# A change to a kernel

A Trainium2 kernel in raw Bass. Each change is traced through the code before it is run; then its result is given, and at the end why.

## The inputs

From the reference program:

~~~python
kernel_name = 'mk_flamingo_gated_d2_seqx_r8_f4e8b2'
~~~

The reference program's inputs, by name, type and shape:

~~~text
x: float32 [4, 256, 256]
ctx_2048: float32 [4, 256, 256]
mask_BxS2_bk0: bool [4, 256]
g_xattn: float32 [2]
g_ffn: float32 [2]
L0_ffn_gate_w: float32 [256, 8]
L0_ffn_w1: float32 [8, 256, 896]
L0_ffn_w2: float32 [8, 896, 256]
L0_ffn_w3: float32 [8, 256, 896]
L1_xattn_norm_w: float32 [256]
L1_xattn_wq: float32 [256, 256]
L1_xattn_wk: float32 [256, 256]
L1_xattn_wv: float32 [256, 256]
L1_xattn_wo: float32 [256, 256]
L1_xattn_wg: float32 [256, 256]
L1_ffn_A: float32 [64, 16, 256]
L1_ffn_B: float32 [64, 256, 16]
L1_ffn_W: float32 [256, 256]
L1_ffn_bias: float32 [256]
~~~

## The kernel

This version passes the check below. Parts that the changes do not touch are left out, as marked.

~~~python
from contextlib import ExitStack
import concourse.bass as bass
from concourse import mybir
from concourse.alu_op_type import AluOpType as ALU
ACT = mybir.ActivationFunctionType
F32 = mybir.dt.float32
F32R = mybir.dt.float32r
BF16 = mybir.dt.bfloat16
I32 = mybir.dt.int32
U32 = mybir.dt.uint32
U8 = mybir.dt.uint8
AX_X = mybir.AxisListType.X
RMAX = bass.bass_isa.ReduceOp.max
P = 128
B, S, D = 4, 256, 256
T = B * S // P
TB = S // P
KD = D // P
FP8_MAX, ACT_EPS, W_EPS = 448.0, 1e-4, 1e-6
LN_EPS, RMS_EPS = 1e-5, 1e-6
E_N, M_F, TOPK = 8, 896, 2
MH = M_F // 2
JF = M_F // P
# ... lines 24 to 33 left out
FIRST, OTHERS = range(TB), range(TB, T)
CHUNKS = [range(0, 2), range(2, 4), range(4, 8)]
X2_BANK = [6, 2]
X3_BANK, Q_BANK = [0, 2, 0], [4, 6, 2]
WE = 2 * KD * M_F + JF * D
WP = WE // W_PIECES
RAW, SLOTS_T = 3, 4
# ... lines 41 to 43 left out
NH, HD = 16, 16
ATT_SCALE = HD ** -0.5
HC = 4
NC = NH // HC
NP = NH // 2
Q_PART = (0, 0, 1)
# ... lines 50 to 54 left out
NA, NR, RTOP = 64, 16, 4
AR = NA * NR
JA = AR // P
def column(e, c):
    return 2 * e + c if c < 2 else 2 * E_N + e
# ... lines 60 to 71 stand in the diff
    out = a["out"]
    ctx = ExitStack()
    with ctx:
        def sb(name, shape, dt=F32):
            return ctx.enter_context(nc.sbuf_tensor(name, shape, dt))
        def sem(name):
            return ctx.enter_context(nc.semaphore(name))
# ... lines 79 to 82 left out
        W = sb("W", [P, E_N * WE])
        SCR_at = nc.sbuf_base
        SCR = sb("SCR", [P, 4608])
        assert SCR_at == W_at + 4 * E_N * WE and nc.sbuf_base == SCR_at + 4 * 4608
        def float32r(name, at, n):
            return nc.alloc_sbuf_tensor_at(name, [P, n], F32R, offset=W_at + 4 * at)
        ident = sb("ident", [P, P])
# ... lines 90 to 102 left out
        PS = ctx.enter_context(nc.psum_tensor("PS", [P, 8 * BANK], F32))
        psum = [PS[:, i * BANK:(i + 1) * BANK] for i in range(8)]
        psbf = [x.bitcast(BF16) for x in psum]
        at = [0]
# ... lines 107 to 166 left out
        k_low = float32r("k_low", late[0] - KD * B * S, KD * B * S)
        early(KD * B * S)
        k_high = float32r("k_high", late[0] - KD * B * S, KD * B * S)
        k_halves = [x.bitcast(F32).rearrange("p (c t) -> p c t", c=KD) for x in (k_high, k_low)]
        v32 = early(T * D)
        post = {"slots": [0, (RAW - 1) * WE], "last": [(RAW - 1) * WE, RAW * WE], "highs": [RAW * WE, m_next[0]], "beside": [m_next[0], E_N * WE]}
        def room_at(where, n):
            post[where][0] += n
            assert post[where][0] <= post[where][1]
            return post[where][0] - n
        def room(where, n):
            at = room_at(where, n)
# ... lines 179 to 184 stand in the diff
        q_halves = [q_parts[:, j, :].bitcast(F32).rearrange("p (c t) -> p c t", c=KD) for j in range(2)]
        l1_raw_room = room("last", 3 * KD * D)
        x4_r = float32r("x4T_parts", post["last"][0] - 4 * D, 4 * D)
        l1_raw = l1_raw_room.rearrange("p (w t d) -> p w t d", w=3, t=KD)
        wo_wide_room = room("last", KD * NH * 32)
        wo_wide = wo_wide_room.rearrange("p (t h w) -> p t h w", t=KD, h=NH)
        qg_wT = room("highs", 2 * KD * D).rearrange("p (w k c) -> p w k c", w=2, k=KD)
        wo_wT = room("highs", NC * D).rearrange("p (c n) -> p c n", c=NC)
        f_at = post["slots"][0]
        Qp_room = room("slots", NP * B * S)
        Qp = float32r("q_packed", f_at, NP * B * S).rearrange("p (h t) -> p h t", h=NP)
        k_at = post["beside"][0]
        room("beside", NP * B * S)
        Kp = float32r("k_packed", k_at, NP * B * S).rearrange("p (h t) -> p h t", h=NP)
        def rows_of(x, i, first, end):
# ... lines 200 to 218 stand in the diff
        attn = [SCR[:, i * NC * S:(i + 1) * NC * S].rearrange("p (c l) -> p c l", c=NC) for i in range(2)]
        assert 2 * NC * S <= T * D
        x3T = SCR[:, T * D:2 * T * D].rearrange("p (k t) -> p k t", k=KD)
        def f_room(at, n):
            return Qp_room[:, at:at + n]
# ... lines 224 to 227 left out
        vecs2, picked, u_s, uT_whole_flat = (f_room((1 + i) * AR, AR) for i in range(4))
        uT_flat, uT_lo_flat = (float32r(name, f_at + i * AR, AR) for name, i in (("uT_high", 5), ("uT_low", 6)))
        uT, uT_whole, uT_lo = (x.rearrange("p (j s) -> p j s", j=JA) for x in (uT_flat, uT_whole_flat, uT_lo_flat))
        norm2 = f_room(7 * AR, NA)
        f_top, unrouted = f_room(7 * AR + 64, 8), f_room(7 * AR + 256, NA)
        routes = [f_room(7 * AR + 96 + i * NA, NA) for i in range(2)]
        v_sum = [f_room(7 * AR + 224 + i * NR, NR) for i in range(2)]
# ... lines 235 to 241 stand in the diff
        HALF = NA // 2
        by_row = lambda x: x.rearrange("p (r a) -> p a r", a=NA)
        from_rows = lambda x: x.rearrange("p (a r) -> p a r", r=NR)
        prep_dst = [by_row(aT[:, n // 2, :])[:, (n % 2) * HALF:(n % 2 + 1) * HALF, :] for n in range(4)]
        prep_lo = [by_row(aT_lo[:, n // 2, :])[:, (n % 2) * HALF:(n % 2 + 1) * HALF, :] for n in range(4)]
        prep_view = [from_rows] * 4 + [lambda x: x] * 5
        prep_src.append([w_raw[:, o, k * P:(k + 1) * P] for k in range(KD) for o in range(KD)])
# ... lines 249 to 255 stand in the diff
        rms = small(T)
        root_spare = small(1)
        mx = small(TB * NH).rearrange("p (t h) -> p t h", t=TB)
        mneg = small(TB * NH).rearrange("p (t h) -> p t h", t=TB)
# ... lines 260 to 335 left out
        s_dn = sem("down_step_done")
        s_yTs, s_yp, s_ys = sem("yT_in_sbuf"), sem("y_in_psum"), sem("y_weighed")
        s_ov_index, s_ov_tiles, s_ov_hT, s_ov_hTs, s_ov_steps = (sem(f"overflow_{x}") for x in ("index", "tiles", "hT", "hTs", "steps"))
# ... lines 339 to 346 left out
        s_kv, s_kvc = sem("kv_products_done"), sem("kv_products_copied")
        s_kpart = sem("key_parts_made")
# ... lines 349 to 355 stand in the diff
        s_l1T, s_l1Tc = sem("layer1_weights_transposed"), sem("layer1_transposes_copied")
# ... lines 357 to 363 stand in the diff
        s_spread = sem("spread_made")
        s_sumst, s_sum, s_inv, s_invw = sem("sums_stored"), sem("sums_landed"), sem("inverses_stored"), sem("inverses_spread_in_sbuf")
        s_og = sem("out_gated")
        s_gt, s_gtc = sem("gate_product_done"), sem("gate_done")
        s_prep, s_preph, s_prepc = (sem(f"map_weights_{x}") for x in ("transposed", "high", "low"))
        s_xlo, s_ulo, s_vs = sem("x4T_low_done"), sem("uT_low_done"), sem("routed_sum_done")
        s_biasr, s_uTw = sem("bias_parts_done"), sem("uT_whole_copied")
        s_S, s_mx = sem("scores_done"), sem("score_max_done")
        s_nm, s_nmp, s_nmc, s_nmd = sem("max_parts_done"), sem("max_transposed"), sem("max_copied"), sem("max_rows_landed")
        s_ST, s_pt = sem("scoresT_done"), sem("probs_done")
        s_PV = sem("pv_done")
        s_vw = sem("values_widened")
# ... lines 376 to 384 left out
        def _(sp):
# ... lines 386 to 418 left out
            for e in range(RAW, E_N):
                sp.wait_ge(s_dn, JF * (e - RAW + 1))
# ... lines 421 to 426 left out
            for n, j in enumerate(K_PART):
                for i in range(2):
                    sp.dma_start(rows_of(Kp, i, n * HD, (n + 1) * HD), KP_d[j].rearrange("(h i d) t -> i d h t", i=2, d=HD)[i]).then_inc(s_kp, 16)
            for i in range(2):
                sp.dma_start(rows_of(Kp, i, ROWS_QK, ROWS_S), ROW_d[0:1, :].unsqueeze(1).to_broadcast([1, NP, B * S])).then_inc(s_kp, 16)
                sp.dma_start(rows_of(Kp, i, ROWS_S, ROWS_ST), ROW_d[1:2, :].unsqueeze(1).to_broadcast([2, NP, B * S])).then_inc(s_kp, 16)
            sp.wait_ge(s_dn, JF * (E_N - 2))
# ... lines 434 to 439 stand in the diff
                with sp.Fori(0, NOV) as i:
                    with sp.If(i < n_over):
# ... lines 442 to 444 left out
                        for n, w in enumerate(("L0_ffn_w1", "L0_ffn_w3")):
                            sp.dma_start(W[:, n * h:(n + 1) * h].rearrange("p (k f) -> p k f", k=KD),
                                         a[w][bass.ds(e, 1)].rearrange("o (k p) f -> p (o k) f", p=P)).then_inc(s_w[0], 16)
                        sp.dma_start(W[:, 2 * h:WE].rearrange("p (j d) -> p j d", j=JF),
# ... lines 449 to 452 left out
            for i, tiles in enumerate(CHUNKS):
                t0, t1 = tiles[0], tiles[-1] + 1
# ... lines 455 to 463 stand in the diff
                for n, j in enumerate(Q_PART):
                    for i in range(2):
                        sp.dma_start(rows_of(Qp, i, n * HD, (n + 1) * HD)[:, :, part],
                                     QP_d[j].rearrange("(h i d) t -> i d h t", i=2, d=HD)[i][:, :, part]).then_inc(s_qpk[h], 16)
            def max_rows(b):
                sp.wait_ge(s_nmc, b + 1)
                for j in range(2):
# ... lines 471 to 477 stand in the diff
                             a["L1_ffn_B"][:, j * P:(j + 1) * P, :].rearrange("a p r -> p a r")).then_inc(s_ffb, 16)
            def inverses_through_memory(b):
                sp.wait_ge(s_A, NC * b + NC)
                sp.dma_start(SUM_d.rearrange("(c j) l -> j c l", j=HC), attn[b % 2][HD:P:32, :, :]).then_inc(s_sumst, 16)
                sp.wait_ge(s_sumst, 16 * (b + 1))
                sp.dma_start(sums, SUM_d.rearrange("h (i x) -> (h i) x", x=NH * S // P)).then_inc(s_sum, 16)
                sp.wait_ge(s_r, b + 1)
                sp.dma_start(INV_d.rearrange("h (i x) -> (h i) x", x=NH * S // P), sums).then_inc(s_inv, 16)
                sp.wait_ge(s_inv, 16 * (b + 1))
                for j in range(HC):
# ... lines 488 to 496 stand in the diff
            with sp.Fori(0, T) as t:
                store(t)
            sp.wait_ge(s_out, 16 * T)
        @block.gpsimd
        def _(pool):
# ... lines 502 to 508 left out
            link(nc.gpsimd.memset(ident[:, :], 0.0))
            nc.gpsimd.affine_select(out=ident[:, :], in_=ident[:, :], compare_op=ALU.not_equal, fill=1.0,
# ... lines 511 to 561 left out
            def key_parts(c):
# ... lines 563 to 565 left out
                nc.gpsimd.tensor_tensor(k_low[:, half], k32[:, half], k_high[:, half].bitcast(F32), ALU.subtract).then_inc(s_kpart, 1)
# ... lines 567 to 581 left out
            def widen_values(b):
                nc.gpsimd.tensor_copy(v_wide[:, :, :, 0:HD],
                                      v_rows[:, bass.ds(b * TB * D, TB * D)].rearrange("p (m h d) -> p m h d", m=TB, d=HD)).then_inc(s_vw, 1)
            def prepare():
                pool.wait_ge(s_dn, JF * (E_N - 2))
# ... lines 587 to 591 left out
                nc.gpsimd.affine_select(out=heads, in_=heads, compare_op=ALU.not_equal, fill=1.0,
                                        base=0, pattern=[[-HC, NC], [-1, HC], [0, 32]], channel_multiplier=1).then_inc(s_spread, 1)
# ... lines 594 to 640 left out
            for b in range(1, B):
                pool.wait_ge(s_PV, b * NC)
# ... lines 643 to 646 left out
            def x4T_low(t, u):
                pool.wait_ge(s_fTc, t + 1)
                nc.gpsimd.tensor_tensor(x4T_lo[u], x4T_whole[u], x4T[u].bitcast(F32), ALU.subtract).then_inc(s_xlo, 1)
# ... lines 650 to 655 left out
            def uT_low(t):
                for h in range(2):
                    pool.wait_ge(s_uTw, 2 * t + h + 1)
                    half = slice(4 * h, 4 * h + 4)
                    nc.gpsimd.tensor_tensor(uT_lo[:, half, :], uT_whole[:, half, :], uT[:, half, :].bitcast(F32), ALU.subtract).then_inc(s_ulo, 1)
# ... lines 661 to 680 left out
        def _(act):
# ... lines 682 to 686 left out
            for n in range(2):
                nc.scalar.activation(kv_wT[:, n, :, :], psum[n].rearrange("p (k c) -> p k c", k=KD), ACT.Copy).then_inc(s_kvTc, 1)
            act.wait_ge(s_kvT, 2)
            for n in range(4):
                nc.scalar.activation(ctxT[:, n // 2, (n % 2) * BANK:(n % 2 + 1) * BANK], psum[2 + n], ACT.Copy).then_inc(s_kvTc, 1)
# ... lines 692 to 695 left out
            for n, bank in enumerate((0, 1, 6, 7)):
                act.wait_ge(s_kv, n + 1)
                nc.scalar.activation(k32[:, n * BANK:(n + 1) * BANK], psum[bank], ACT.Copy).then_inc(s_kvc, 1)
            def split_high(e, n):
                if n == 0:
                    act.wait_ge(s_w[e % RAW], 48 * (e // RAW + 1))
                    if e >= 2:
                        act.wait_ge(s_h3, JF * (e - 1))
                if n == 4 and e >= 2:
                    act.wait_ge(s_dn, JF * (e - 1))
                part = slice(n * WP, (n + 1) * WP)
                nc.scalar.activation(w_hi[e % 2][:, part], wt(e)[:, part], ACT.Copy).then_inc(s_whi, 1)
            act.wait_ge(s_tr, 1)
            for k in range(KD):
                nc.scalar.activation(qxT[:, k, :], psbf[4 + k][:, 0:T * P], ACT.Copy).then_inc(s_trc, 1)
# ... lines 711 to 713 left out
            nc.scalar.activation(qcT[:, 0, :], psbf[2][:, 0:T * P], ACT.Copy).then_inc(s_trc, 1)
# ... lines 715 to 719 left out
            for t in range(T):
                act.wait_ge(s_xa, t + 1)
                for n in range(TB):
                    last = nc.scalar.activation(cs[:, t * D + n * P:t * D + (n + 1) * P], psum[t][:, n * P:(n + 1) * P], ACT.Copy,
                                                scale=coef[:, t, 0, n:n + 1])
                last.then_inc(s_blk, 1)
            root(2, EARLY)
            def copy_values(n):
                act.wait_ge(s_kv, n + 5)
                nc.scalar.activation(v32[:, n * BANK:(n + 1) * BANK], psum[n], ACT.Copy).then_inc(s_kvc, 1)
# ... lines 730 to 733 left out
            for n in range(4):
# ... lines 735 to 737 left out
                nc.scalar.activation(xnT[:, n % 2, (n // 2) * BANK:(n // 2 + 1) * BANK], psum[X2_BANK[n // 2] + n % 2], ACT.Copy).then_inc(s_x2Tc, 1)
# ... lines 739 to 742 left out
            def x_high(e):
                act.wait_ge(s_xTp, e + 1)
                nc.scalar.activation(xT_hi[e % 2], banks(6), ACT.Copy).then_inc(s_xhi, 1)
# ... lines 746 to 750 left out
            def h_high(n):
                act.wait_ge(s_hm, n + 1)
                if n >= SLOTS_T:
                    act.wait_ge(s_dn, n - SLOTS_T + 1)
                nc.scalar.activation(hT_hi[:, n % SLOTS_T, :], h_s[n % 2], ACT.Copy).then_inc(s_hhi, 1)
            def copy_yT(e):
                act.wait_ge(s_dn, JF * (e + 1))
                if e:
                    act.wait_ge(s_yp, e)
                nc.scalar.activation(yT_s[:, :, 0:CAP], banks(4), ACT.Copy).then_inc(s_yTs, 1)
            def weigh_y(e, c):
# ... lines 762 to 765 left out
                nc.scalar.activation(ys[e % 2][0:n, c, :], psum[6 + c // 2][0:n, (c % 2) * D:(c % 2 + 1) * D], ACT.Copy,
                                     scale=slot_gate[0:n, col:col + 1]).then_inc(s_ys, 1)
# ... lines 768 to 791 left out
            with act.If(0 < n_over):
                with act.Fori(0, NOV) as i:
                    with act.If(i < n_over):
                        act.wait_ge(s_xTp, i + E_N + 1)
                        nc.scalar.activation(xoT, psum[6][:, 0:D].rearrange("p (k s) -> p k s", k=KD), ACT.Copy).then_inc(s_xhi, 1)
# ... lines 797 to 800 left out
                        act.wait_ge(s_dn, i + NSTEP + 1)
                        nc.scalar.activation(yo, psum[7][:, 0:D], ACT.Copy, scale=slot_gate[:, bass.ds(i + NCOL, 1)]).then_inc(s_ys, 1)
                act.sem_inc(s_alone, 1)
            nc.scalar.activation(root_spare, eps_ln[:, 0:1], ACT.Sqrt)
# ... lines 805 to 810 stand in the diff
                nc.scalar.activation(rms[:, t], rms[:, t], ACT.Sqrt).then_inc(s_std, 1)
            root(4, FIRST)
            root_rms(5, FIRST)
            for i, tiles in enumerate(CHUNKS):
                at, n = tiles[0] * P, len(tiles) * P
                for k in range(KD):
                    act.wait_ge(s_x3T, 2 * i + k + 1)
                    nc.scalar.activation(x3T[:, k, at:at + n], psum[X3_BANK[i] + k][:, 0:n], ACT.Copy,
                                         scale=nw[:, k:k + 1]).then_inc(s_x3Tc, 1)
                if i == 0:
                    root(6, OTHERS)
                    root_rms(7, OTHERS)
                for c in range(KD):
                    act.wait_ge(s_q, 2 * i + c + 1)
                    nc.scalar.activation(q_parts[:, 0, c * B * S + at:c * B * S + at + n], psum[Q_BANK[i] + c][:, 0:n], ACT.Copy, scale=ATT_SCALE).then_inc(s_qh, 1)
# ... lines 826 to 829 left out
            for n in range(2):
                nc.scalar.activation(wo_wT[:, 2 * n:2 * n + 2, :], psum[2 + n].rearrange("p (c o) -> p c o", c=2), ACT.Copy).then_inc(s_l1Tc, 1)
            def copy_x4T(t, u, bank=4, at=0):
                act.wait_ge(s_fT, t + 1)
                if not isinstance(t, int) or t >= 2:
                    act.wait_ge(s_xlo, t - 1)
# ... lines 836 to 844 stand in the diff
                    act.wait_ge(s_ST, g + 1)
                    if hp % 2 == 0 and (not isinstance(b, int) or g >= 4):
                        act.wait_ge(s_PV, b * 4 + hp // 2 - 1)
                    nc.scalar.activation(probs[hp % 4].rearrange("p g m l -> p (g m l)"), PS[:, 2 * BANK:4 * BANK], ACT.Exp).then_inc(s_pt, 1)
                    if hp == 0 and b:
# ... lines 850 to 862 stand in the diff
                    copy_chunk(b, 3, u)
            def copy_chunk(b, c, u):
                act.wait_ge(s_PV, b * 4 + c + 1)
                if c == 0 and (not isinstance(b, int) or b >= 2):
                    act.wait_ge(s_O, b - 1)
                nc.scalar.activation(attn[u][:, c, :], psum[6][:, 0:S], ACT.Copy).then_inc(s_A, 1)
            for b in range(B):
                exps(b, b % 2)
            def squares(t, u):
                act.wait_ge(s_V, t + 1)
                if not isinstance(t, int) or t:
                    act.wait_ge(s_ar, t)
                nc.scalar.activation(vecs2.rearrange("p (a r) -> p r a", r=NR), PS[:, 2 * u * BANK:(2 * u + 2) * BANK].rearrange("p (r a) -> p r a", a=NA), ACT.Square).then_inc(s_sq, 1)
            def copy_uT(t):
                for h in range(2):
                    act.wait_ge(s_uT, 2 * t + h + 1)
                    if h == 0 and (not isinstance(t, int) or t):
                        act.wait_ge(s_D, t)
                    src = psum[4 + h].rearrange("p (j s) -> p j s", s=P)
                    nc.scalar.activation(uT[:, 4 * h:4 * h + 4, :], src, ACT.Copy).then_inc(s_uTc, 1)
                    nc.scalar.activation(uT_whole[:, 4 * h:4 * h + 4, :], src, ACT.Copy).then_inc(s_uTw, 1)
# ... lines 884 to 904 left out
        def _(v):
# ... lines 906 to 964 left out
            nc.vector.tensor_tensor(qx_bf, xs, mag, ALU.subtract).then_inc(s_qx, 1)
# ... lines 966 to 968 left out
            nc.vector.tensor_tensor(qc_bf, cs, mag_c, ALU.subtract).then_inc(s_qc, 1)
# ... lines 970 to 1005 left out
            def split_low(e, n):
                v.wait_ge(s_whi, W_PIECES * e + n + 1)
                part = slice(n * WP, (n + 1) * WP)
                nc.vector.tensor_tensor(w_lo[e % RAW][:, part], wt(e)[:, part], w_hi[e % 2][:, part].bitcast(F32), ALU.subtract).then_inc(s_wlo, 1)
# ... lines 1010 to 1023 left out
            nc.vector.tensor_tensor(wtk[:, 0:T], t8[:, :, 1], t8[:, :, 0], ALU.subtract).then_inc(s_dl, 1)
# ... lines 1025 to 1088 left out
            def x_low(e):
                v.wait_ge(s_xhi, e + 1)
                nc.vector.tensor_tensor(xT_lo[e % 2], banks(6), xT_hi[e % 2].bitcast(F32), ALU.subtract).then_inc(s_xlo2, 1)
# ... lines 1092 to 1095 left out
            def h_low(n):
                v.wait_ge(s_hhi, n + 1)
                nc.vector.tensor_tensor(hT_lo[:, n % SLOTS_T, :], h_s[n % 2], hT_hi[:, n % SLOTS_T, :].bitcast(F32), ALU.subtract).then_inc(s_hlo, 1)
# ... lines 1099 to 1117 left out
            with v.If(0 < n_over):
# ... lines 1119 to 1140 left out
                with v.Fori(0, NOV) as i:
                    with v.If(i < n_over):
# ... lines 1143 to 1149 left out
                        nc.vector.tensor_copy(hoT[:, 4:JF, :], psum[5][:, 0:(JF - 4) * P].rearrange("p (j s) -> p j s", s=P)).then_inc(s_ov_hTs, 1)
                v.sem_inc(s_alone, 1)
            def mean_square(n, tiles):
                t = slice(tiles[0], tiles[-1] + 1)
                invert_std(n, tiles)
                link(nc.vector.tensor_tensor(rms[:, t], rstd[:, t], rstd[:, t], ALU.mult))
                link(nc.vector.tensor_tensor(rms[:, t], rms[:, t], mv[:, t, 1], ALU.mult))
                nc.vector.tensor_scalar(rms[:, t], rms[:, t], RMS_EPS, None, ALU.add).then_inc(s_var, 1)
            def both_norms(n, tiles):
                t = slice(tiles[0], tiles[-1] + 1)
# ... lines 1160 to 1165 stand in the diff
            both_norms(5, FIRST)
            normalise(x3n, FIRST).then_inc(s_x3n, 1)
            for i in (1, 2):
                v.wait_ge(s_x2[i], 16)
            variances(OTHERS)
            mean_square(6, OTHERS)
            both_norms(7, OTHERS)
            for tiles in CHUNKS[1:]:
                normalise(x3n, tiles).then_inc(s_x3n, 1)
            for i, tiles in enumerate(CHUNKS):
                at, n = tiles[0] * P, len(tiles) * P
                for c in range(KD):
                    part = slice(c * B * S + at, c * B * S + at + n)
                    v.wait_ge(s_qh, 2 * i + c + 1)
                    nc.vector.scalar_tensor_tensor(q_parts[:, 1, part], psum[Q_BANK[i] + c][:, 0:n], ATT_SCALE, q_parts[:, 0, part].bitcast(F32),
                                                   ALU.mult, ALU.subtract).then_inc(s_qp, 1)
            nc.vector.tensor_copy(ones_part[0:1, :], ones_row[0:1, :])
            link(nc.vector.tensor_copy(bias_parts[0:1, 0:D], bias_row[0:1, :]))
            nc.vector.tensor_tensor(bias_parts[0:1, D:2 * D], bias_row[0:1, :], bias_parts[0:1, 0:D].bitcast(F32), ALU.subtract).then_inc(s_biasr, 1)
            by_head = mx.rearrange("p t (i h) -> p i t h", i=2)
            def max_pair(b, hp):
                if b and hp == 0:
                    v.wait_ge(s_nm, b)
                v.wait_ge(s_S, b * NP + hp + 1)
                at = pair_banks(b, hp)
                nc.vector.tensor_reduce(by_head[:, :, :, hp], PS[:, at * BANK:(at + 2) * BANK].rearrange("p (i t m) -> p i t m", i=2, t=TB),
                                        AX_X, ALU.max).then_inc(s_mx, 1)
            def max_parts(b):
                v.wait_ge(s_mx, b * NP + NP)
                nc.vector.tensor_scalar(mneg, mx, -1.0, NO_KEY, ALU.mult, ALU.min).then_inc(s_nm, 1)
            def max_copy(b):
# ... lines 1197 to 1199 left out
                at = max_bank(b)
                nc.vector.tensor_copy(mT[0:NH, 0, :], psum[at][0:NH, 0:S]).then_inc(chain, 1)
                v.wait_ge(chain, b + 1)
                nc.vector.tensor_tensor(mT[0:NH, 1, :], psum[at][0:NH, 0:S], mT[0:NH, 0, :].bitcast(F32), ALU.subtract).then_inc(s_nmc, 1)
            def invert_sums(b):
                if b < THROUGH_MEMORY:
                    v.wait_ge(s_sum, 16 * (b + 1))
                    raw, done = sums, sums
                else:
                    v.wait_ge(s_D0, b + 1 - THROUGH_MEMORY)
                    raw, done = inv_raw[0:NH, :], inv[0:NH, :]
                nc.vector.tensor_scalar(raw, sums if b < THROUGH_MEMORY else psum[7][0:NH, 0:S], 1.0 / -MASKED, None, ALU.max).then_inc(chain2, 1)
                v.wait_ge(chain2, b + 1)
                nc.vector.reciprocal(done, raw).then_inc(s_r, 1)
            def apply_inverses(b, g, u):
                half = attn[u][:, 2 * g:2 * g + 2, :].rearrange("p c l -> p (c l)")
                if b < THROUGH_MEMORY:
                    v.wait_ge(s_invw, 16 * HC * (b + 1))
                    inverses = inv_wide[:, 2 * g:2 * g + 2, :].rearrange("p c l -> p (c l)")
                else:
                    v.wait_ge(s_rp, 2 * (b - THROUGH_MEMORY) + g + 1)
                    inverses = psum[7]
                nc.vector.tensor_tensor(half, half, inverses, ALU.mult).then_inc(s_an, 1)
            def gate_out(b):
                v.wait_ge(s_O, b + 1)
# ... lines 1225 to 1235 stand in the diff
                nc.vector.tensor_scalar(x4n[u], X[:, bass.ds(t, 1), :].rearrange("p t d -> p (t d)"), mean_of(t), rstd[:, bass.ds(t, 1)],
                                        ALU.subtract, ALU.mult).then_inc(s_xf, 1)
            def mean_of(t):
                return mv[:, bass.ds(t, 1), 0:1].rearrange("p t o -> p (t o)")
# ... lines 1240 to 1273 stand in the diff
            max_copy(0)
            for hp in range(AHEAD):
                max_pair(1, hp)
# ... lines 1277 to 1284 stand in the diff
            FS = 4
            def route(t, u):
# ... lines 1287 to 1299 left out
                if not isinstance(t, int) or t >= 2:
# ... lines 1301 to 1336 left out
        def _(pe):
# ... lines 1338 to 1440 left out
            def down(e, j):
# ... lines 1442 to 1456 left out
                last.then_inc(s_dn, 1)
# ... lines 1458 to 1479 left out
            with pe.If(0 < n_over):
# ... lines 1481 to 1483 left out
                with pe.Fori(0, NOV) as i:
                    with pe.If(i < n_over):
# ... lines 1486 to 1499 left out
                        for j in range(JF):
                            last = nc.tensor.transpose(psum[4 + j // 4][:, (j % 4) * P:(j % 4 + 1) * P], ho[:, j * P:(j + 1) * P], ident[:, :])
                        last.then_inc(s_ov_hT, 1)
                        pe.wait_ge(s_ov_hTs, i + 1)
                        for j in range(JF):
                            at_w = 2 * KD * M_F + j * D
                            last = nc.tensor.matmul(psum[7][:, 0:D], hoT[:, j, :], W[:, at_w:at_w + D], start=(j == 0), stop=(j == JF - 1))
                        last.then_inc(s_dn, 1)
# ... lines 1508 to 1512 left out
            for n in range(2):
                for k in range(KD):
# ... lines 1515 to 1524 stand in the diff
                    last.then_inc(s_x3T, 1)
                pe.wait_ge(s_x3Tc, 2 * i + 2)
                for c in range(KD):
                    for k in range(KD):
                        last = nc.tensor.matmul(psum[Q_BANK[i] + c][:, 0:n], qg_wT[:, 0, k, c * P:(c + 1) * P], x3T[:, k, at:at + n],
                                                start=(k == 0), stop=(k == KD - 1))
                    last.then_inc(s_q, 1)
            def gate(t):
                for k in range(KD):
                    last = nc.tensor.matmul(psum[4 + t // 2][:, (t % 2) * D:(t % 2 + 1) * D], x3T[:, k, t * P:(t + 1) * P], qg_wT[:, 1, k, :],
                                            start=(k == 0), stop=(k == KD - 1))
                if t % 2:
# ... lines 1537 to 1544 stand in the diff
                    for lt in range(TB):
                        for i in range(2):
                            rows = slice(i * ROW_HALF, i * ROW_HALF + ROWS_S)
                            last = nc.tensor.matmul(psum[at + i][:, lt * S:(lt + 1) * S], Qp[rows, hp, b * S + lt * P:b * S + (lt + 1) * P],
                                                    Kp[rows, hp, b * S:(b + 1) * S], start=True, stop=True)
                last.then_inc(s_S, 1)
            def max_transposes(b):
# ... lines 1552 to 1554 left out
                for lt in range(TB):
                    last = nc.tensor.transpose(psum[max_bank(b)][0:NH, lt * P:(lt + 1) * P], mneg[:, lt, :], ident[:, :])
# ... lines 1557 to 1567 left out
            def pv(b, c):
                pe.wait_ge(s_pt, b * 8 + 2 * c + 2)
                if c == 0:
                    pe.wait_ge(s_vw, b + 1)
# ... lines 1572 to 1579 left out
            def gather_sums(b, u):
                pe.wait_ge(s_A, b * 4 + 4)
                if not isinstance(b, int) or b:
                    pe.wait_ge(s_og, b)
                for c in range(NC):
                    last = nc.tensor.matmul(psum[7][0:NH, 0:S], sum_cols[:, c * NH:(c + 1) * NH], attn[u][:, c, :],
                                            start=(c == 0), stop=(c == NC - 1))
                last.then_inc(s_D0, 1)
            def inverse_rows(b, g):
                pe.wait_ge(s_r, b + 1)
                if g:
                    pe.wait_ge(s_an, 2 * b + 1)
                for c in range(2):
                    last = nc.tensor.matmul(psum[7][:, c * S:(c + 1) * S], spread[:, 2 * g + c, :], inv, start=True, stop=True)
                last.then_inc(s_rp, 1)
            def out_product(b, u, lt):
# ... lines 1596 to 1602 stand in the diff
                    last = nc.tensor.matmul(psum[7][:, lt * D:(lt + 1) * D], attn[u][:, c, lt * P:(lt + 1) * P], wo_wT[:, c, :],
# ... lines 1604 to 1619 stand in the diff
                for k in range(KD):
                    last = nc.tensor.transpose(psum[bank][:, at + k * P:at + (k + 1) * P], x4n[u][:, k * P:(k + 1) * P], ident[:, :])
                last.then_inc(s_fT, 1)
            def attention(b, u):
                ahead = b + 1 < B
                for hp in range(8):
# ... lines 1626 to 1658 stand in the diff
                scores(0, hp)
                if hp == 0:
                    pe.wait_ge(s_qp, 4)
                gate(hp)
            max_transposes(0)
            pe.wait_ge(s_qp, 6)
            pe.wait_ge(s_wop, 1)
            for c in range(NC):
                for o in range(KD):
                    last = nc.tensor.transpose(psum[2 + c // 2][:, (c % 2) * D + o * P:(c % 2) * D + (o + 1) * P],
                                               wo_wide[:, o, c * HC:(c + 1) * HC, :].rearrange("p h w -> p (h w)"), ident[:, :])
            last.then_inc(s_l1T, 1)
            pe.wait_ge(s_gtc, 4)
            pe.wait_ge(s_l1Tc, 4)
            pe.wait_ge(s_qpk[1], 16 * 2 * len(Q_PART))
# ... lines 1674 to 1678 left out
            gather_sums(B - 1, 1)
            def vectors(t, u):
                pe.wait_ge(s_fTc, 2 if isinstance(t, int) and t == 0 else t + 1)
                if isinstance(t, int) and t == 0:
                    pe.wait_ge(s_prepc, len(prep_src))
                elif isinstance(t, int) and t == 1:
# ... lines 1685 to 1704 left out
            def base(t, u):
                if isinstance(t, int) and t == 0:
                    pe.wait_ge(s_A, 4 * B)
                elif isinstance(t, int) and t == 1:
# ... lines 1709 to 1711 left out
                if isinstance(t, int) and t == 0:
                    pe.wait_ge(s_biasr, 1)
                acc = psum[6 + u][:, 0:D]
                for h in range(2):
                    nc.tensor.matmul(acc, ones_part[0:1, :], bias_parts[0:1, h * D:(h + 1) * D], start=(h == 0), stop=False)
                for k in range(KD):
                    nc.tensor.matmul(acc, x4T[u][:, k, :], wT[:, k, :], start=False, stop=False)
                    nc.tensor.matmul(acc, x4T[u][:, k, :], wT_lo[:, k, :], start=False, stop=False)
                    nc.tensor.matmul(acc, x4T_lo[u][:, k, :], wT[:, k, :], start=False, stop=False)
            def delta_high(t, u, h):
                pe.wait_ge(s_uTc, 2 * t + h + 1)
# ... lines 1723 to 1729 stand in the diff
                    pe.wait_ge(s_ulo, 2 * t + h + 1)
                    for j in range(4 * h, 4 * h + 4):
                        last = nc.tensor.matmul(acc, uT_lo[:, j, :], bT[:, j, :], start=False, stop=(j == JA - 1))
                last.then_inc(s_D, 1)
            def maps(t, u, ahead=3):
                if ahead >= 2:
                    vectors(t + 2, u)
                transpose_u(t)
                if ahead >= 1:
                    base(t + 1, 1 - u)
                delta_high(t, u, 0)
                if ahead >= 3:
# ... lines 1742 to 1780 left out
~~~

## The check

Each version is built for the chip and then run in the instruction-level simulator with its race detector on. The run must end, and the outputs must be finite and agree with the reference within bounds. A version can fail by a data race, a semaphore race, a deadlock, NaN or inf, wrong values, a read of memory that it has not written, or a refusal by the build. The simulator fills memory that was never written with NaN and refuses most reads of bytes that still belong to an earlier tile. The race detector takes semaphore waits and drains, with what follows from them, as order. Queue order serves between TensorE's matmuls and transposes, except in the row-tile case below; on another engine it does not order a compute instruction's write after an earlier compute instruction's read, whatever the distance. It also counts as data races, when nothing orders them, two engines on one PSUM bank and 32-partition quadrant, reads included; two matmuls from different row tiles of one tiling mode into one bank and quadrant; and two Pool instructions in which different Q7 cores both read or both write the same 16 partitions, the cores being counted from each operand's start partition. A wait on an engine's compute instruction covers its earlier compute instructions. Most reads of SBUF or PSUM bytes last written under another tensor's name are refused, padding included.

## Change 1, to the kernel above

~~~diff
--- before.py
+++ after.py
@@ -60,12 +60,16 @@
 def pair_ahead(b, hp):
     return (b + 1, AHEAD + hp) if hp < NP - AHEAD else (b + 2, hp - AHEAD)
 def pair_banks(b, hp):
-    return 4 * (hp % 2) if b else 0
+    return (4 if b else 2) * (hp % 2)
 def max_bank(b):
     return 7 if b else 0
-THROUGH_MEMORY = 2
+THROUGH_MEMORY = 3
+MAPS_EARLY = 4
+MAP_STEPS = {(B - 2, 5): 4, (B - 2, 6): 5, (B - 2, 7): 6, (B - 1, 1): 7, (B - 1, 2): 8}
 def score_groups(b, hp):
-    return 3 if b == 0 or hp in (1, 3, 5) else 1
+    return (3, 2 + hp % 2, 2 - hp % 2)[b]
+def map_bank(n):
+    return 2 * (n < MAPS_EARLY) + n % 2
 def bc(ap, n):
     return ap.unsqueeze(2).to_broadcast([ap.shape[0], ap.shape[1], n])
 def flamingo(nc, a):
@@ -179,6 +183,8 @@
             return W[:, at:at + n]
         def room_r(where, name, n):
             return float32r(name, room_at(where, n), n)
+        probs_w = room("highs", 4 * 1024)
+        a_raw = probs_w[:, 0:JA * D].rearrange("p (j d) -> p j d", j=JA)
         q_at = post["highs"][0]
         q_parts_room = room("highs", 2 * KD * B * S)
         q_parts = float32r("q_parts", q_at, 2 * KD * B * S).rearrange("p (j n) -> p j n", j=2)
@@ -200,19 +206,19 @@
             return x[i * ROW_HALF + first:i * ROW_HALF + end].bitcast(F32)
         v_wide = room("beside", TB * NH * 32).rearrange("p (m h w) -> p m h w", m=TB, h=NH)
         v_rows = room("last", T * D)
-        bT_lo = float32r("bT_low", post["last"][0] - T * D, T * D).rearrange("p (j d) -> p j d", j=JA)
-        probs_w = room("highs", 4 * 1024)
-        wT_lo = float32r("wT_low", E_N * WE + 2 * T * D, KD * D).rearrange("p (k n) -> p k n", k=KD)
+        bT_lo = [float32r(name, at, JA // 2 * D).rearrange("p (j d) -> p j d", j=JA // 2)
+                 for name, at in (("bT_low_first", E_N * WE + T * D + NC * S), ("bT_low_second", post["last"][0] - T * D))]
+        wT_lo = float32r("wT_low", q_at + KD * AR + 2 * KD * D, KD * D).rearrange("p (k n) -> p k n", k=KD)
         probs = [probs_w[:, i * 1024:(i + 1) * 1024].rearrange("p (g m l) -> p g m l", g=2, m=TB) for i in range(4)]
         gate_s = room("slots", T * D)
         misc_room = room_r("beside", "bias_parts", 2 * D + P)
         inv_raw, inv = room("slots", S), room("last", S)
         spread = room("last", NC * P).rearrange("p (c m) -> p c m", c=NC)
         o_tmp = room("highs", TB * D)
-        a_raw = room("highs", JA * D).rearrange("p (j d) -> p j d", j=JA)
         b_raw = q_parts_room[:, 0:KD * AR].rearrange("p (j n) -> p j n", j=KD)
         w_raw = q_parts_room[:, KD * AR:KD * AR + KD * D].rearrange("p (t d) -> p t d", t=KD)
         aT = room_r("highs", "aT_high", KD * AR).rearrange("p (k n) -> p k n", k=KD)
+        aT_lo = room_r("highs", "aT_low", KD * AR).rearrange("p (k n) -> p k n", k=KD)
         bT = room_r("highs", "bT_high", JA * D).rearrange("p (j d) -> p j d", j=JA)
         wT = float32r("wT_high", q_at + KD * AR + KD * D, KD * D).rearrange("p (k n) -> p k n", k=KD)
         x3n = SCR[:, 0:T * D]
@@ -235,7 +241,6 @@
         mT = float32r("max_rows", E_N * WE + 2 * T * D, 2 * S).rearrange("p (j l) -> p j l", j=2)
         inv_wide = SCR[:, T * D:T * D + NC * S].rearrange("p (c l) -> p c l", c=NC)
         sums = small(NH * S // P)
-        aT_lo = float32r("aT_low", E_N * WE + T * D, KD * AR).rearrange("p (k n) -> p k n", k=KD)
         bias_parts, ones_part = misc_room[:, 0:2 * D], misc_room[:, 2 * D:2 * D + P]
         assert AR == B * S and 7 * AR + 256 + NA * RTOP <= NP * B * S
         prep_src = [[a_raw[:, (n % 2) * 4 + j, (n // 2) * P:(n // 2 + 1) * P] for j in range(4)] for n in range(4)]
@@ -249,7 +254,7 @@
         prep_dst.append(wT.rearrange("p k n -> p (k n)"))
         prep_src += [[b_raw[:, o, j * P:(j + 1) * P] for j in (2 * n, 2 * n + 1) for o in range(KD)] for n in range(JA // 2)]
         prep_lo.append(wT_lo.rearrange("p k n -> p (k n)"))
-        prep_lo += [bT_lo[:, 2 * n:2 * n + 2, :].rearrange("p j d -> p (j d)") for n in range(JA // 2)]
+        prep_lo += [bT_lo[n // 2][:, 2 * (n % 2):2 * (n % 2) + 2, :].rearrange("p j d -> p (j d)") for n in range(JA // 2)]
         prep_scale = [1.0] * 5 + [1.0 / RTOP ** 2] * 4
         prep_dst += [bT[:, 2 * n:2 * n + 2, :].rearrange("p j d -> p (j d)") for n in range(JA // 2)]
         nw = small(KD)
@@ -349,7 +354,7 @@
         s_maskrow = sem("mask_row_made")
         s_kvst, s_kpst = sem("values_and_rows_stored"), sem("key_parts_stored")
         s_prew = sem("layer1_weights_landed")
-        s_ffw = sem("ffn1_weights_landed")
+        s_ffa, s_ffw = sem("ffn1_A_landed"), sem("ffn1_W_landed")
         s_kp = sem("keys_packed")
         s_vr = sem("values_landed")
         s_wop = sem("wo_widened")
@@ -357,7 +362,7 @@
         s_x3n = sem("x3n_done")
         s_x3T, s_x3Tc = sem("x3n_transposed"), sem("x3n_transposes_copied")
         s_q, s_qh, s_qp = sem("q_done"), sem("q_high_done"), sem("q_parts_done")
-        s_qst, s_qpk = ([sem(f"{x}{h}") for h in range(2)] for x in ("q_parts_stored", "q_packed"))
+        s_qst, s_qpk = ([sem(f"{x}{h}") for h in range(len(CHUNKS))] for x in ("q_parts_stored", "q_packed"))
         s_last = sem("last_tile_added")
         s_ffb = sem("ffn1_B_landed")
         s_A, s_D0, s_r, s_rp, s_an = (sem(x) for x in ("pv_copied", "sums_gathered", "sums_inverted", "inverses_spread", "halves_normalised"))
@@ -434,6 +439,8 @@
             for n, w in enumerate(("L1_xattn_wq", "L1_xattn_wg", "L1_xattn_wo")):
                 sp.dma_start(l1_raw[:, n, :, :], a[w].rearrange("(t p) d -> p t d", p=P)).then_inc(s_prew, 16)
             sp.dma_start(v_rows.rearrange("p (t d) -> p t d", d=D), V_d.rearrange("(t p) d -> p t d", p=P)).then_inc(s_vr, 16)
+            sp.wait_ge(s_dn, JF * (E_N - 1))
+            sp.dma_start(a_raw, a["L1_ffn_A"].rearrange("a r d -> (a r) d").rearrange("(j p) d -> p j d", p=P)).then_inc(s_ffa, 16)
             sp.wait_ge(s_eid, 1)
             n_over = sp.value_load(over_i[0:1, 0:1], min_val=0, max_val=NOV)
             with sp.If(0 < n_over):
@@ -455,9 +462,9 @@
                 sp.dma_start(X[:, t0:t1, :], ACC_d[t0 * P:t1 * P, :].rearrange("(t p) d -> p t d", p=P)).then_inc(s_x2[i], 16)
             for i in range(2):
                 sp.dma_start(rows_of(Qp, i, ROWS_QK, ROWS_S), ROW_d[1:2, :].unsqueeze(1).to_broadcast([1, NP, B * S])).then_inc(s_kp, 16)
-            for h, (tiles, made) in enumerate(((FIRST, 2), (OTHERS, 6))):
+            for h, tiles in enumerate(CHUNKS):
                 part = slice(tiles[0] * P, (tiles[-1] + 1) * P)
-                sp.wait_ge(s_qp, made)
+                sp.wait_ge(s_qp, KD * (h + 1))
                 for j in range(2):
                     sp.dma_start(QP_d[j].rearrange("(c p) t -> p c t", p=P)[:, :, part], q_halves[j][:, :, part]).then_inc(s_qst[h], 16)
                 sp.wait_ge(s_qst[h], 32)
@@ -471,7 +478,6 @@
                     for i in range(2):
                         sp.dma_start(rows_of(Qp, i, ROWS_S + j, ROWS_S + j + 1)[:, :, bass.ds(b * S, S)], mT[i * NP:(i + 1) * NP, j, :].bitcast(F32)).then_inc(s_nmd, 16)
             max_rows(0)
-            sp.dma_start(a_raw, a["L1_ffn_A"].rearrange("a r d -> (a r) d").rearrange("(j p) d -> p j d", p=P)).then_inc(s_ffw, 16)
             sp.dma_start(w_raw, a["L1_ffn_W"].rearrange("(t p) d -> p t d", p=P)).then_inc(s_ffw, 16)
             for j in range(KD):
                 sp.dma_start(b_raw[:, j, :].rearrange("p (a r) -> p a r", r=NR),
@@ -488,9 +494,10 @@
                     sp.dma_start(inv_wide[j * 32:(j + 1) * 32, :, :],
                                  INV_d.rearrange("(c j) l -> j c l", j=HC)[j:j + 1, :, :].to_broadcast([32, NC, S])).then_inc(s_invw, 16)
             for b in range(1, B):
-                if 0 <= b - 2 < THROUGH_MEMORY:
+                if b >= 2:
                     inverses_through_memory(b - 2)
                 max_rows(b)
+            inverses_through_memory(B - 2)
             def store(t):
                 sp.wait_ge(s_fin, t + 1)
                 sp.dma_start(out.rearrange("b s d -> (b s) d")[bass.ds(t * P, P), :], X[:, bass.ds(t, 1), :].rearrange("p t d -> p (t d)")).then_inc(s_out, 16)
@@ -805,6 +812,11 @@
             act.wait_ge(s_l1T, 1)
             for n in range(2):
                 nc.scalar.activation(qg_wT[:, n, :, :], psum[n].rearrange("p (k c) -> p k c", k=KD), ACT.Copy).then_inc(s_l1Tc, 1)
+            def map_weights(n):
+                act.wait_ge(s_prep, n + 1)
+                nc.scalar.activation(prep_dst[n], prep_view[n](psum[map_bank(n)]), ACT.Copy, scale=prep_scale[n]).then_inc(s_preph, 1)
+            for n in range(MAPS_EARLY):
+                map_weights(n)
             def root_rms(n, tiles):
                 t = slice(tiles[0], tiles[-1] + 1)
                 act.wait_ge(s_var, n)
@@ -836,9 +848,6 @@
                 src = psum[bank][:, at:at + D].rearrange("p (k s) -> p k s", k=KD)
                 nc.scalar.activation(x4T_whole[u], src, ACT.Copy)
                 nc.scalar.activation(x4T[u], src, ACT.Copy).then_inc(s_fTc, 1)
-            def map_weights(n):
-                act.wait_ge(s_prep, n + 1)
-                nc.scalar.activation(prep_dst[n], prep_view[n](psum[n % 2]), ACT.Copy, scale=prep_scale[n]).then_inc(s_preph, 1)
             def exps(b, u):
                 for hp in range(NH // 2):
                     g = b * 8 + hp
@@ -850,13 +859,11 @@
                         copy_chunk(b - 1, 3, 1 - u)
                     if hp % 2 == 0 and hp:
                         copy_chunk(b, hp // 2 - 1, u)
-                    if isinstance(b, int) and b == B - 1 and hp < len(prep_dst) - 2:
-                        map_weights(hp)
-                    if isinstance(b, int) and b == B - 1 and hp == 4:
+                    if (b, hp) in MAP_STEPS:
+                        map_weights(MAP_STEPS[b, hp])
+                    if b == B - 1 and hp == 5:
                         root(8, EARLY)
-                if isinstance(b, int) and b == B - 1:
-                    for n in range(len(prep_dst) - 2, len(prep_dst)):
-                        map_weights(n)
+                if b == B - 1:
                     act.wait_ge(s_fT, 2)
                     copy_x4T(0, 0, 1, 0)
                     copy_x4T(1, 1, 1, D)
@@ -1160,6 +1167,13 @@
                 v.wait_ge(s_std, n)
                 link(nc.vector.reciprocal(rms[:, t], rms[:, t]))
                 link(nc.vector.tensor_tensor(rstd[:, t], rstd[:, t], rms[:, t], ALU.mult))
+            def map_weights(n):
+                if n == len(prep_dst) - JA // 4:
+                    v.wait_ge(s_vw, B)
+                v.wait_ge(s_preph, n + 1)
+                nc.vector.scalar_tensor_tensor(prep_lo[n], prep_view[n](psum[map_bank(n)]), prep_scale[n], prep_dst[n].bitcast(F32), ALU.mult, ALU.subtract).then_inc(s_prepc, 1)
+            for n in range(MAPS_EARLY):
+                map_weights(n)
             v.wait_ge(s_x2[0], 16)
             variances(FIRST)
             mean_square(4, FIRST)
@@ -1225,11 +1239,6 @@
                 if not isinstance(b, int) or b:
                     v.wait_ge(s_oe, b)
                 nc.vector.scalar_tensor_tensor(o_tmp, psum[7], tg[:, 1:2], gate_s[:, bass.ds(b * TB * D, TB * D)], ALU.mult, ALU.mult).then_inc(s_og, 1)
-            def map_weights(n):
-                if n == len(prep_dst) - JA // 2:
-                    v.wait_ge(s_vw, B)
-                v.wait_ge(s_preph, n + 1)
-                nc.vector.scalar_tensor_tensor(prep_lo[n], prep_view[n](psum[n % 2]), prep_scale[n], prep_dst[n].bitcast(F32), ALU.mult, ALU.subtract).then_inc(s_prepc, 1)
             def norm_tile(t, u):
                 if not isinstance(t, int) or t >= 2:
                     v.wait_ge(s_fT, t - 1)
@@ -1240,34 +1249,28 @@
             def attention(b, u):
                 ahead = b + 1 < B
                 for hp in range(8):
-                    if b >= 2 and hp == 1:
+                    if (b, hp) in ((2, 4), (3, 2)):
                         gate_out(b - 2)
-                    if ahead and b and hp == 3:
+                    if b and hp == 3:
                         invert_sums(b - 1)
                     if pair_ahead(b, hp)[0] < B:
                         max_pair(*pair_ahead(b, hp))
-                    if not ahead and hp == 2:
-                        invert_sums(b - 1)
-                    if not ahead and hp in (5, 6):
-                        apply_inverses(b - 1, hp - 5, 1 - u)
-                    if ahead and b and hp == 6:
-                        apply_inverses(b - 1, 0, 1 - u)
-                        apply_inverses(b - 1, 1, 1 - u)
                     if ahead and hp == AHEAD - 1:
                         max_parts(b + 1)
                     if ahead and hp == AHEAD:
                         max_copy(b + 1)
-                    if not ahead and hp < len(prep_dst) - 2:
-                        map_weights(hp)
-                    if not ahead and hp == 7:
-                        gate_out(b - 1)
-                    if not ahead and hp == 2:
+                    if (b, hp) in MAP_STEPS:
+                        map_weights(MAP_STEPS[b, hp])
+                    if b == B - 1 and hp == 4:
                         v.wait_ge(s_oe, B // 2)
                         variances(EARLY)
-                    if not ahead and hp == 6:
+                    if b == B - 1 and hp == 6:
                         invert_std(8, EARLY)
                         norm_tile(0, 0)
                         norm_tile(1, 1)
+                    if b and hp == 7:
+                        apply_inverses(b - 1, 0, 1 - u)
+                        apply_inverses(b - 1, 1, 1 - u)
             for hp in range(NP):
                 max_pair(0, hp)
             max_parts(0)
@@ -1277,8 +1280,7 @@
             v.wait_ge(s_spread, 1)
             for b in range(B):
                 attention(b, b % 2)
-            for n in range(len(prep_dst) - 2, len(prep_dst)):
-                map_weights(n)
+            gate_out(B - 2)
             invert_sums(B - 1)
             apply_inverses(B - 1, 0, 1)
             apply_inverses(B - 1, 1, 1)
@@ -1515,10 +1517,26 @@
                     for c in range(KD):
                         last = nc.tensor.transpose(psum[n][:, k * D + c * P:k * D + (c + 1) * P], l1_raw[:, n, c, k * P:(k + 1) * P], ident[:, :])
             last.then_inc(s_l1T, 1)
+            def map_weights(n):
+                if n == 0:
+                    pe.wait_ge(s_ffa, 16)
+                if n == MAPS_EARLY:
+                    pe.wait_ge(s_mx, NP * B)
+                    pe.wait_ge(s_ffw, 16)
+                    pe.wait_ge(s_ffb, 32)
+                if n >= 2:
+                    pe.wait_ge(s_prepc, n - 1)
+                for j, src in enumerate(prep_src[n]):
+                    last = nc.tensor.transpose(psum[map_bank(n)][:, j * P:(j + 1) * P], src, ident[:, :])
+                last.then_inc(s_prep, 1)
+            for n in range(MAPS_EARLY):
+                map_weights(n)
             pe.wait_ge(s_l1Tc, 2)
             for i, tiles in enumerate(CHUNKS):
                 at, n = tiles[0] * P, len(tiles) * P
                 pe.wait_ge(s_x3n, i + 1)
+                if i == 1:
+                    pe.wait_ge(s_prepc, MAPS_EARLY)
                 for k in range(KD):
                     for t, tt in enumerate(tiles):
                         last = nc.tensor.transpose(psum[X3_BANK[i] + k][:, t * P:(t + 1) * P], x3n[:, tt * D + k * P:tt * D + (k + 1) * P], ident[:, :])
@@ -1537,8 +1555,8 @@
                     last.then_inc(s_gt, 1)
             def scores(b, hp, groups=1):
                 g, at = b * NP + hp, pair_banks(b, hp)
-                if g:
-                    pe.wait_ge(s_mx, g if b == 0 or g == NP else g - 1)
+                if g >= 2:
+                    pe.wait_ge(s_mx, g - 1)
                 if b == 1 and hp == 0:
                     pe.wait_ge(s_nmc, 1)
                 for again in range(groups):
@@ -1596,7 +1614,7 @@
                 if lt == 0:
                     pe.wait_ge(s_an, 2 * b + 2)
                     if b < THROUGH_MEMORY:
-                        pe.wait_ge(s_nmc, b + 3)
+                        pe.wait_ge(s_nmc, min(b + 3, B))
                     if b:
                         pe.wait_ge(s_og, b)
                 for c in range(NC):
@@ -1604,16 +1622,6 @@
                                             start=(c == 0), stop=(c == NC - 1))
                 if lt == TB - 1:
                     last.then_inc(s_O, 1)
-            def map_weights(n):
-                if n == 0:
-                    pe.wait_ge(s_nmc, B)
-                    pe.wait_ge(s_ffw, 32)
-                    pe.wait_ge(s_ffb, 32)
-                if n >= 2:
-                    pe.wait_ge(s_prepc, n - 1)
-                for j, src in enumerate(prep_src[n]):
-                    last = nc.tensor.transpose(psum[n % 2][:, j * P:(j + 1) * P], src, ident[:, :])
-                last.then_inc(s_prep, 1)
             def transpose_x4(t, u, bank=4, at=0):
                 pe.wait_ge(s_xf, t + 1)
                 pe.sem_inc(s_alone, 1)
@@ -1626,33 +1634,26 @@
                     if hp == 0:
                         pe.wait_ge(s_nmd, 64 * (b + 1))
                     scores_T(b, hp)
+                    if b == 1 and hp == 0:
+                        pe.wait_ge(s_qpk[2], 16 * 2 * len(Q_PART))
                     if b and hp == 0:
                         pv(b - 1, 3)
-                    if b >= 2 and hp == 0:
-                        out_product(b - 2, u, 1)
                     if hp and hp % 2 == 0:
                         pv(b, hp // 2 - 1)
-                    if not ahead and hp == 2:
-                        gather_sums(b - 1, 1 - u)
-                    if not ahead and hp in (4, 5):
-                        inverse_rows(b - 1, hp - 4)
+                    if (b, hp) in ((2, 1), (2, 3), (3, 0), (3, 1)):
+                        out_product(b - 2, u, hp // (4 - b))
                     if pair_ahead(b, hp)[0] < B:
                         scores(*pair_ahead(b, hp), score_groups(b, hp))
                     if ahead and hp == AHEAD:
                         max_transposes(b + 1)
-                    if not ahead and hp in (6, 7):
-                        out_product(b - 1, 1 - u, hp - 6)
-                    if ahead and b and hp == 7:
-                        out_product(b - 1, 1 - u, 0)
-                    if not ahead and hp < len(prep_src) - 2:
-                        map_weights(hp)
+                    if (b, hp) in MAP_STEPS:
+                        map_weights(MAP_STEPS[b, hp])
                 if not ahead:
-                    for n in range(len(prep_src) - 2, len(prep_src)):
-                        map_weights(n)
-                    pe.wait_ge(s_prepc, len(prep_src) - 1)
                     transpose_x4(0, 0, 1, 0)
                     transpose_x4(1, 1, 1, D)
                     pv(b, 3)
+                    for lt in range(TB):
+                        out_product(b - 1, 1 - u, lt)
             pe.wait_ge(s_kp, 16 * (2 * len(K_PART) + 6))
             pe.wait_ge(s_qpk[0], 16 * 2 * len(Q_PART))
             for hp in range(NP):
@@ -1723,7 +1724,7 @@
                 acc = psum[6 + u][:, 0:D]
                 for j in range(4 * h, 4 * h + 4):
                     nc.tensor.matmul(acc, uT[:, j, :], bT[:, j, :], start=False, stop=False)
-                    nc.tensor.matmul(acc, uT[:, j, :], bT_lo[:, j, :], start=False, stop=False)
+                    nc.tensor.matmul(acc, uT[:, j, :], bT_lo[j // 4][:, j % 4, :], start=False, stop=False)
             def delta_low(t, u):
                 acc = psum[6 + u][:, 0:D]
                 for h in range(2):
~~~

### Trace

1. Hunks in order.
- Top helpers: `pair_banks(0, hp)` goes from bank 0 always to `2 * (hp % 2)`. `THROUGH_MEMORY` becomes 3. `MAP_STEPS`, `MAPS_EARLY` and `map_bank` are new, and `score_groups` changes.
- Rooms: `probs_w` comes first in "highs" with `a_raw` inside it. `bT_lo` is split in two, and `wT_lo` and `aT_lo` move.
- `prep_lo` indexing follows the split.
- Semaphores: `s_ffa` is new; `s_qst` and `s_qpk` become three each.
- SP: the A load comes earlier, Q parts go out per chunk, the A load on `s_ffw` is dropped, and inverses go through memory for three batches.
- ACT: maps 0..3 run early and the rest at `MAP_STEPS`.
- DVE: the same, with gate_out, invert_sums and apply_inverses moved.
- PE: early maps, waits in `scores`, `s_nmc` capped at B, the attention schedule, and a new wait on `s_qpk[2]`.
- delta_high: indexing of `bT_lo`.

2. Room in "highs". Before: 4096+1024+1024+4096+512+2048+2048+2048 = 16896 words. After: probs 4096, q_parts 4096, qg 1024, wo 1024, o_tmp 512, aT 2048, aT_lo 2048, bT 2048 = 16896. The total is the same, so the assert in `room_at` holds as before.

3. Moved low parts. `wT_lo` is at q_at+3072..3584; `wT` ends at q_at+3072 and `w_raw` at q_at+2560, so they are disjoint. `bT_low_first` is at SCR 3072..4096, between `inv_wide` (2048..3072) and `mT` (4096..4608). It overlaps `x3T`, whose last readers are the gate products, long before (2,6). `bT_low_second` lies over `v_rows`. It is first written by n=7, where DVE has `v.wait_ge(s_vw, B)`: `len(prep_dst) - JA // 4` = 9-2 = 7. Closed.

4. `a_raw` inside `probs_w`. It lands after `s_dn` = 49, that is after expert 6. It sits at words 16128..18176, the start of "highs"; the lines that place `w_hi` and the overflow scratch are left out. Later, `exps` writes probs after waiting on `s_ST`, a PE instruction behind the four early maps, so the transposes of `a_raw` are covered. PE waits `s_ffa` 16 at n=0.

5. Early maps. Banks 2,3,2,3. For n=2 PE waits `s_prepc` 1; DVE waits `s_preph`, ACT waits `s_prep`. ACT and DVE both reach these before anything that needs later PE work, so there is no cycle. Chunk 1 of x3 uses `X3_BANK[1]` = 2 and waits `s_prepc` 4. Closed.

6. Late maps. n=4 waits `s_mx` 32, `s_ffw` 16 and `s_ffb` 32, with banks 0 and 1. `pair_ahead` runs consistently only with AHEAD = 4: `(b + 2, hp - AHEAD)` must start at 0 when hp = NP-AHEAD. So `max_pair(3, 7)` is issued at (2,3), before map 4 at (2,5). The removed wait `s_prepc` 8 before `transpose_x4(0, 0, 1, 0)`: does anything else protect bank 1? PE waits `s_xf`, which norm_tile raises on DVE at (3,6), behind maps 7 and 8 at (3,1) and (3,2). A wait on an engine's compute instruction covers its earlier compute instructions. Closed.

7. Scores of batch 0, the changed banks. hp=0: banks 0,1. hp=1: `2 * 1` = 2, so banks 2 and 3. hp=2: banks 0,1 again. The wait is now `if g >= 2: pe.wait_ge(s_mx, g - 1)`. For g=2 it is `s_mx` 1, for g=7 it is 6, for g=8 (batch 1, bank 0, last written by scores at g=6) it is 7. The two-deep rotation against DVE's max reads is right.

8. What else lives in banks 2 and 3 then? `Q_BANK = [4, 6, 2]`: the third chunk, tiles 4..7, n = 512, puts its Q products in psum[2] and psum[3], filling both. ACT reads them (`s_qh` 5 and 6) and DVE reads them in the `scalar_tensor_tensor` that raises `s_qp` to 5 and 6. Which PE wait before `scores(0, 1)` covers `s_qp` 6?
- `s_kp`: K parts and constant rows, issued by SP before the chunk loop.
- `s_qpk[0]`: SP waited `s_qp` 2 for that.
- after `scores(0, 0)`: `pe.wait_ge(s_qp, 4)`, the second chunk, which frees banks 4..7 for gate.
- `gate(0)` shows no wait.
- `scores(0, 1)`: g = 1, below 2, so no `s_mx` wait.
The next is `pe.wait_ge(s_qp, 6)`, only after the loop. `s_mx` 1 at hp=2 would also imply it, since `max_pair(0, 0)` follows the Q parts on DVE, but that is one pair too late.

9. So the matmuls of `scores(0, 1)` write banks 2 and 3 with nothing ordering them after the ACT and DVE reads of chunk 2. Previously batch 0 used banks 0 and 1 only, and each g≥1 waited `s_mx` g. The Trainium skill's PSUM page says a TensorE write and another engine's read on one bank and quadrant collide, and that the hardware does not arbitrate. This is unordered on every schedule, even where store and reload latency keeps them apart.

10. The split `s_qpk`. `pair_ahead(0, 4)` = (2, 0): PE calls `scores(2, 0)` during attention(0), reading `Qp` columns 512.., which belong to chunk 2. `s_qpk[1]` now covers only tiles 2 and 3. The wait on `s_qpk[2]` sits at (1,0), after four such calls (2,0)..(2,3). `s_nmd` 64 counts later-issued DMAs; the Trainium skill's DMA page says completion is not FIFO per issuing engine, so it does not stand for the packed Q. A second unordered access, SBUF this time.

11. Bank 7. `gate_out(0)` moves to DVE (2,4), behind `max_parts(3)` at (2,3). PE's `max_transposes(3)` at (2,4) writes bank 7, which gate_out reads. Its waits are left out; if it waits only on `s_nm`, this is no longer covered. Undecided.

12. Through-memory order. SP: max_rows(1), inverses 0, max_rows(2), inverses 1, max_rows(3), inverses 2. invert_sums(0) on DVE at (1,3) needs `s_sum`, which needs `s_A` 4, from ACT at (1,0). apply at (1,7) precedes out_product(0) at (2,1) and (2,3), where `hp // 2` = 0, 1; for batch 3 `hp // 1` = 0, 1. `min(b + 3, B)` caps 5 at 4 for b=2. No cycle found.

13. Weighing. Rooms, map steps and inverses hold on the printed lines. The earliest fault is step 8, the PSUM conflict on banks 2 and 3 at `scores(0, 1)`; step 10 follows during attention(0). Both are races certain by order. The forecast is a data race.

Verdict before the run: it fails with a data race (chance of passing: 4 in 100).

### Result

The version failed with a data race.

~~~text
PsumBankConflict: PSUM bank conflict (core 0): PE WRITE(PS) and the earlier Activation READ(PS) both use PSUM bank 2, partitions 0-31, and nothing orders them: the earlier instruction is Activation instruction #280 and engine PE is only synchronized with Activation instructions through #279.
Prior Instruction I-1445 : ACT Activation wait:S[q_done]>=5 out=[dt.float32r@q_parts_62_set+512:[[4096, 128], [1, 512]]] in=[dt.float32@PS_set+1024:[[4096, 128], [1, 512]], 0, 0.25, 0] func=ActivationFunctionType.Copy  update:S[q_high_done]++1
Current Instruction I-4611 :  PE Matmult out=[dt.float32@PS_set+1024:[[4096, 128], [1, 256]]] in=[dt.float32r@k_packed_65_set+1024:[[8192, 49], [1, 256]], dt.float32r@q_packed_64_set+1024:[[8192, 49], [1, 128]]] start_tensor_calc=True stop_tensor_calc=True tile_size=(64, 128) tile_position=(0, 0) 
~~~

## Trying a fix

Step 8 found it: Activation #280, the `s_q` 5 copy out of bank 2, against the PE Matmult of `scores(0, 1)`, waiting only for `s_qp` 4. PE needs `s_qp` 6 there. Step 10's `s_qpk[2]` wait must move to (0,4). Step 11's bank 7 likely needs `s_og` 1.

~~~diff
--- before.py
+++ after.py
@@ -1635,5 +1635,5 @@
                         pe.wait_ge(s_nmd, 64 * (b + 1))
                     scores_T(b, hp)
-                    if b == 1 and hp == 0:
+                    if b == 0 and hp == NP - AHEAD:
                         pe.wait_ge(s_qpk[2], 16 * 2 * len(Q_PART))
                     if b and hp == 0:
@@ -1646,4 +1646,6 @@
                         scores(*pair_ahead(b, hp), score_groups(b, hp))
                     if ahead and hp == AHEAD:
+                        if b == B - 2:
+                            pe.wait_ge(s_og, 1)
                         max_transposes(b + 1)
                     if (b, hp) in MAP_STEPS:
@@ -1660,5 +1662,5 @@
                 scores(0, hp)
                 if hp == 0:
-                    pe.wait_ge(s_qp, 4)
+                    pe.wait_ge(s_qp, 6)
                 gate(hp)
             max_transposes(0)
~~~

`s_qp` 6 follows both readers of banks 2 and 3, and its PE products are already issued. `s_qpk[2]` now precedes `scores(2, 0)`; its DMAs are issued before `max_rows(0)`, so no cycle arises. `gate_out(0)` needs `s_O` 1 from (2,3) and nothing from PE at (2,4), so the `s_og` wait can end. Left-out waits in the shifted attention schedule remain the main risk, since the first race hid everything behind it. Chance of passing: 76 in 100.

The patched version passed the check.

The run reported neither the race of step 8 nor one at step 10; the patched version was not run on a chip. `s_qp` 6 orders both readers of banks 2 and 3 before `scores(0, 1)`. It also holds back `gate(0)`, which writes bank 4 and does not need that order. The `s_og` wait guesses at left-out lines and may be surplus order; no run tested it or the `s_qpk[2]` move alone. The later `s_qp` 6 wait is now redundant.

## Why change 1 failed

The deciding rule is in the message and on the Trainium skill's PSUM page: two engines on one bank and quadrant need an order, and the hardware neither arbitrates nor stalls. The old kernel kept the scores of batch 0 in banks 0 and 1, so its later `s_qp` wait came in time. It also waited for `s_mx` 1 before `scores(0, 1)`, which would have covered both readers; the change moved the banks and dropped that wait. A chip is exposed to a collision error or to Q overwritten before it is read, depending on timing; not run.

The trace in hindsight. Steps 8 and 9 decided it, and the message names their pair.

Step 10's second fault is real in the printed order of the code, though no run reported it: its four look-ahead calls come before the `s_qpk[2]` wait at (1,0). The patched version has that wait at (0,4), ahead of the first of them.

Step 11 rested on left-out waits. The patched version adds an `s_og` wait there, so its pass does not tell whether those waits would have been enough. Step 4's unseen neighbours of `a_raw` are untouched by the patch, and for the simulator that doubt closes. AHEAD = 4 in step 6 was inferred from `pair_ahead`.

To carry over. When a change puts a product into other PSUM banks or relaxes its waits, list the last accesses of other engines to each bank it writes, and find the wait that covers them before the first write. When a DMA's semaphore is split by chunk, see that each chunk's wait comes before the first read of that chunk, look-ahead reads included.
